# A change to a kernel

A Trainium2 kernel in raw Bass. Each change is traced through the code before it is run; then its result is given, and at the end why.

## The inputs

From the reference program:

~~~python
kernel_name = 'mk_conv_preact_d2_conv_nchw64_r2_425499'
~~~

The reference program's inputs, by name, type and shape:

~~~text
x: float32 [16, 32, 128, 128]
L0_conv_att_w1: float32 [17, 32]
L0_conv_bn_gamma: float32 [17]
L0_conv_bn_beta: float32 [17]
L0_conv_att_w2: float32 [4, 17]
L0_conv_weight: float32 [4, 32, 1, 3, 3]
L0_conv_conv1_w: float32 [32, 32]
L0_conv_conv1_b: float32 [32]
L1_conv_w_hidden: float32 [192, 32]
L1_conv_w_dw: float32 [192, 1, 3, 3]
L1_conv_norm_w: float32 [64]
L1_conv_norm_b: float32 [64]
L1_conv_w_out: float32 [32, 64]
~~~

## The kernel

This version passes the check below. Parts that the changes do not touch are left out, as marked.

~~~python
from contextlib import ExitStack
from itertools import islice
import numpy as np
import concourse.bass as bass
from concourse import mybir
EPS = 1e-5
TEMPERATURE = 30.0
X_SCALE = 256.0
TINY = 1e-30
TABLES = {"tables": (("identity", 128), ("inverse", 128), ("w_out", 64), ("cross_sign", 1)),
          "weights": (("quarter_mean", 128), ("eye", 32), ("w1", 128), ("w2", 4), ("dyn_w", 36), ("conv1", 32),
                      ("conv1_b", 1), ("gamma", 1), ("beta", 1), ("hidden_qk", 32), ("dw_qk", 9), ("hidden_v", 32),
                      ("dw_v", 9), ("norm_w", 1), ("norm_b", 1))}
def constants():
    p = np.arange(128)
    same_channel = (p[:, None] % 32 == p[None, :] % 32).astype(np.float32)
    out = {"identity": np.eye(128, dtype=np.float32), "quarter_mean": same_channel / 4}
    out["eye"] = np.tile(np.eye(32, dtype=np.float32), (4, 1))
    u, v = np.divmod(np.arange(64), 8)
    mirror = 8 * (-u % 8) + -v % 8
    real = np.flatnonzero(mirror == np.arange(64))
    pairs = np.flatnonzero(mirror > np.arange(64))
# ... lines 23 to 27 left out
    for tap in range(9):
# ... lines 29 to 32 left out
    row, tap = np.divmod(np.arange(72), 9)
# ... lines 34 to 36 left out
    out["inverse"] = np.tile(np.concatenate([inverse[0], inverse[1]], axis=1) / 64, (4, 1)).astype(np.float32)
    out["cross_sign"] = np.tile(np.where(np.arange(32) < len(pairs), -1, 1)[:, None], (4, 1)).astype(np.float32)
    return out
def build(nc, t, out):
    f32, f16 = mybir.dt.float32, mybir.dt.float16
    ALU, ACT, X_AXIS = mybir.AluOpType, mybir.ActivationFunctionType, mybir.AxisListType.X
    x = t["x"]
    NB, C, H, W = x.shape
    PIX = H * W
    Q = 4
    QPIX = PIX // Q
    NCH = QPIX // 512
    WP = W + 2
    HALF = H // 2 + 2
    BAND = H // Q + 2
    WIN = 100
    LAST = 2 * NB - 1
    def dram(name, shape, dt):
        return nc.dram_tensor(name, shape, dt, kind="Internal").ap()
# ... lines 56 to 58 left out
    with ctx:
        def sb(name, cols, dt=f32, rows=128):
            return ctx.enter_context(nc.sbuf_tensor(name, [rows, cols], dt))[:, :]
        banks = [ctx.enter_context(nc.psum_tensor(f"bank{i}", [128, 512], f32))[:, :] for i in range(8)]
        def semaphore(name):
            return ctx.enter_context(nc.semaphore(name))
        def positive(value):
            return not isinstance(value, int) or value > 0
        s_small_in = semaphore("small_in")
        s_x_in = [semaphore(f"x_in{s}") for s in range(3)]
        s_x2_out = [semaphore(f"x2_out{s}") for s in range(3)]
        s_pads_stored = semaphore("pads_stored")
        s_xn_out = semaphore("xn_out")
        s_transforms_in = semaphore("transforms_in")
        s_xs_in = [semaphore(f"xs_in{s}") for s in range(3)]
        s_res_in = semaphore("res_in")
        s_out_stored = semaphore("out_stored")
        s_x_edges = semaphore("x_edges")
        s_pads_zero = semaphore("pads_zero")
        s_pool_consts = semaphore("pool_consts")
        s_win_room = semaphore("win_room")
        s_prep = semaphore("prep")
        s_prep_qk = semaphore("prep_qk")
        s_prep_v = semaphore("prep_v")
        s_qk_t = semaphore("qk_t")
        s_v_t = semaphore("v_t")
        s_hidden_hi = semaphore("hidden_hi")
        s_v_hi = semaphore("v_hi")
        s_low_qk = semaphore("low_qk")
        s_low_parts = semaphore("low_parts")
        s_taps_mm = semaphore("taps_mm")
        s_taps = semaphore("taps")
        s_g_mm = semaphore("g_mm")
        s_g_ready = semaphore("g_ready")
        s_st = {k: semaphore(f"st{k}") for k in (1, 2)}
        s_mv = semaphore("mv")
        s_mean_mm = semaphore("mean_mm")
        s_dev = semaphore("dev")
        s_dev_sq = semaphore("dev_sq")
        s_varq = semaphore("varq")
        s_var_mm = semaphore("var_mm")
        s_ve = semaphore("ve")
        s_rstd = semaphore("rstd")
        s_neg_mean = semaphore("neg_mean")
        s_centred = semaphore("centred")
        s_halo_zero = semaphore("halo_zero")
        s_shift1 = semaphore("shift1")
        s_quarter_xn = semaphore("quarter_xn")
        s_pooled_mm = semaphore("pooled_mm")
        s_pooled = semaphore("pooled")
        s_hid_mm = semaphore("hid_mm")
        s_hid = semaphore("hid")
        s_hid_relu = semaphore("hid_relu")
        s_logit_mm = semaphore("logit_mm")
        s_neg_max = semaphore("neg_max")
        s_neg_max_t = semaphore("neg_max_t")
        s_gate_exp = semaphore("gate_exp")
        s_gate_den = semaphore("gate_den")
        s_gate = semaphore("gate")
        s_chan_scale = semaphore("chan_scale")
        s_exps = semaphore("exps")
        s_exp_inv = semaphore("exp_inv")
        s_att = semaphore("att")
        s_att_mm = semaphore("att_mm")
        s_att_all = semaphore("att_all")
        s_agg = semaphore("agg")
        s_taps_w = semaphore("taps_w")
        s_conv_w = semaphore("conv_w")
        s_conv_mm = semaphore("conv_mm")
        s_x2_ready = semaphore("x2_ready")
        s_scale2 = semaphore("scale2")
        s_shift2 = semaphore("shift2")
        s_xh_ready = semaphore("xh_ready")
        s_x2n_ready = semaphore("x2n_ready")
        s_xl_ready = semaphore("xl_ready")
        s_win_ready = semaphore("win_ready")
        s_hidden_mm = semaphore("hidden_mm")
        s_h_ready = semaphore("h_ready")
        s_q_mm = semaphore("q_mm")
        s_q_copied = semaphore("q_copied")
        s_k_mm = semaphore("k_mm")
        s_prod_ready = semaphore("prod_ready")
        s_spectrum = semaphore("spectrum")
        s_inverse_mm = semaphore("inverse_mm")
        s_y_ready = semaphore("y_ready")
        s_pixel_stats = semaphore("pixel_stats")
        s_pixel_mean = semaphore("pixel_mean")
        s_y_centred = semaphore("y_centred")
        s_var_eps = semaphore("var_eps")
        s_root = semaphore("root")
        s_y_norm = semaphore("y_norm")
        s_turned = semaphore("turned")
        s_t_copied = semaphore("t_copied")
        s_v_mm = semaphore("v_mm")
        s_gated = semaphore("gated")
        s_project_mm = semaphore("project_mm")
        s_res_done = semaphore("res_done")
        def at(ap, offset, *dims):
            return bass.AP(tensor=ap.tensor, offset=ap.offset + offset, ap=[ap.ap[0]] + [list(d) for d in dims])
        t_bank, f_bank = banks[4], banks[6]
        ring_banks = banks[0:3]
        q_bank, k_banks = banks[0], banks[1:3]
        v_banks = [banks[3], banks[5], banks[7]]
        inverse_banks, last_inverse_banks = v_banks + [t_bank], ring_banks + [f_bank]
        def i_banks(e):
            return inverse_banks if e < 3 else last_inverse_banks
        taps_banks = [banks[5], banks[6]]
        WORDS = 53200
        arena = sb("arena", WORDS)
        top = [0]
        def take(cols, dt=f32):
            words = cols if dt == f32 else (cols + 1) // 2
            if words >= 16:
                top[0] = -(-top[0] // 16) * 16
            a = arena[:, top[0]:top[0] + words]
            top[0] += words
            assert top[0] <= WORDS, top[0]
            return a if dt == f32 else a.bitcast(dt)
        def take_tables(name):
            pack, first = take(t[name].shape[1]), 0
            for n, cols in TABLES[name]:
                small[n] = pack[:, first:first + cols]
                first += cols
            return pack
        small = {}
        packs = {"tables": take_tables("tables")}
        ident = small["identity"]
        hidden_w = take(128, f16)
        v_w = take(9 * 64, f16)
        powers = take(8)
        tiny = {n: take(c) for n, c in (("v_scale", 1), ("v_shift", 1), ("pixel_stats", 96), ("pixel_mean", 32), ("var_eps", 32), ("rstd", 32))}
        phases = top[0]
        xq = [take(BAND * W) for _ in range(3)]
        x2_1, x2_2 = [take(QPIX) for _ in range(2)]
        conv_w = [take(9 * 32) for _ in range(2)]
        first_image_free = top[0]
        x2_0 = take(QPIX)
# ... lines 196 to 218 left out
        Y = take(64 * 64)
        gated = [take(512) for _ in range(2)]
# ... lines 221 to 228 left out
        def image(b):
            return b if 0 <= b < NB else None
        def psum_of(t, r):
            return banks[r] if t == 0 else banks[(4, 5, 6, 0)[r]]
        PIECES = ((0, 0), (0, 1), (0, 2), (0, 3), (1, 3), (1, 0), (1, 1), (1, 2))
        def columns(k):
            t, r = PIECES[k]
            return slice(1024 * r + 512 * t, 1024 * r + 512 * t + 512)
        @block.sync
        def _(sp):
            def load_x(b, quarters):
                flat = x[b].rearrange("c h w -> c (h w)")
                for q in quarters:
                    first, last = max(q * (H // Q) - 1, 0), min((q + 1) * (H // Q) + 1, H)
                    at_row = first - (q * (H // Q) - 1)
                    sp.dma_start(xq[b % 3][32 * q:32 * q + 32, at_row * W:(at_row + last - first) * W],
                                 flat[:, first * W:last * W]).then_inc(s_x_in[b % 3], 16)
            def store_x2(b):
                rows = x2_d[b].rearrange("ch (r c e) -> ch r c e", r=4, c=4)
                for c in range(4):
                    sp.dma_start(rows[:, :, c, :], x2[b % 3][32 * c:32 * c + 32, :].rearrange("p (r e) -> p r e", r=4)).then_inc(
                        s_x2_out[b % 3], 16)
            def store_xn(b):
                for part, buf in ((0, xh), (1, xl)):
                    rows = xn_d[b, part, :, 1:H + 1, :].rearrange("ch (r c y) w -> ch r c (y w)", r=4, c=4)
                    for c in range(4):
                        sp.dma_start(rows[:, :, c, :], buf[32 * c:32 * c + 32, :].rearrange("p (r e) -> p r e", r=4)).then_inc(
                            s_xn_out, 16)
            def load_transforms():
                for buf, name in ((spectra, "spectra"), (row_mask, "row_mask"), (tap_rows, "tap_rows")):
                    rows, cols = t[name].shape
                    sp.dma_start(buf[0:rows, 0:cols], t[name]).then_inc(s_transforms_in, 16)
            def load_xs(u, paced=True):
                b, half = divmod(u, 2)
                for g in range(4):
                    src = xn_d[b, g % 2, :, half * (H // 2):half * (H // 2) + HALF, :].rearrange("c h w -> c (h w)")
                    sp.dma_start(xs[u % 3][32 * g:32 * g + 32, :], src).then_inc(s_xs_in[u % 3], 16)
                    if paced:
                        sp.wait_ge(s_xs_in[u % 3], 64 * (u // 3) + 16 * (g + 1))
# ... lines 268 to 296 left out
            def image_rows(base, b, half, jr, s):
                first = (half * 8 + 2 * s + jr) * 8 * W
                return base[b, :, half * (PIX // 2):(half + 1) * (PIX // 2)].rearrange(
                    "c (l r) -> c l r", l=2)[:, :, first - half * (PIX // 2):first - half * (PIX // 2) + 8 * W]
            def load_res(u, pair):
                for s in range(2):
                    p0 = 64 * pair + 32 * s
                    sp.dma_start(res[p0:p0 + 32, :].rearrange("p (l r) -> p l r", l=2),
                                 image_rows(x2_d, u // 2, u % 2, pair, s)).then_inc(s_res_in, 16)
            def store_res(u):
                y = out.rearrange("b c h w -> b c (h w)")
                sp.wait_ge(s_res_done, 4 * (u + 1))
                for part in range(4):
                    pair, s = divmod(part, 2)
                    sp.dma_start(image_rows(y, u // 2, u % 2, pair, s),
                                 res[32 * part:32 * part + 32, :].rearrange("p (l r) -> p l r", l=2)).then_inc(s_out_stored, 16)
                    sp.wait_ge(s_out_stored, 64 * u + 16 * (part + 1))
# ... lines 314 to 355 left out
            def roots(u):
                for p in range(8):
                    pool.wait_ge(s_var_eps, 8 * u + p + 1)
                    slot = slice(8 * (p % 4), 8 * (p % 4) + 8)
                    pool.tensor_tensor(tiny["rstd"][:, slot], tiny["var_eps"][:, slot], powers, ALU.pow).then_inc(s_root, 1)
                    pool.wait_ge(s_root, 8 * u + p + 1)
# ... lines 362 to 364 left out
        def _(pe):
# ... lines 366 to 403 left out
            TAPS = ((0, 1), (0, 0), (0, 2), (1, 0), (1, 2), (2, 0), (2, 2), (1, 1), (2, 1))
            def conv_step(b, t, i):
# ... lines 406 to 408 left out
                for r in range(4):
# ... lines 410 to 424 left out
                    if i == 8:
                        mm.then_inc(s_conv_mm, 1)
            def transform_step(step):
                for m in range(16 * step // 18, 16 * (step + 1) // 18):
                    if m % 8 == 0:
                        pe.wait_ge(s_taps, m // 8 + 1)
                    if m > 3:
                        pe.wait_ge(s_g_ready, m - 3)
                    pe.matmul(banks[m % 4], spectra[0:96, 128 * (m % 8):128 * (m % 8) + 128], taps[m // 8][0:96, :],
                              start=True, stop=True).then_inc(s_g_mm, 1)
            pe.wait_ge(s_low_parts, 1)
            for b in range(-1, NB):
# ... lines 437 to 445 left out
            def hidden_group(u, g, ring):
                if g % 4 == 0:
                    pe.wait_ge(s_win_ready, 8 * u + g // 4 + 1)
                if g < 3 and positive(16 * u):
                    pe.wait_ge(s_y_ready, 16 * u - 3 + g)
                if len(ring) == 4 and g == 1:
                    pe.wait_ge(s_x2_ready, NCH * NB)
# ... lines 453 to 455 left out
                for i in range(4):
                    first = (4 * (g % 4) + i) * WIN
                    for low, high in ((0, 64), (64, WIN)):
                        mm = pe.matmul(ring[g % len(ring)][low:high, 128 * i:128 * i + 128], w[:, first + low:first + high], hidden_w,
                                       start=True, stop=True)
                mm.then_inc(s_hidden_mm, 1)
            def v_chunk(u, k, jr, groups, between, middle=None):
                chunk = 2 * k + jr
                if chunk < 3:
                    pe.wait_ge(s_y_ready, 16 * u + 9 + chunk)
                else:
                    pe.wait_ge(s_gated, 8 * u + chunk - 2)
                for tap in range(9):
                    dy, dx = tap // 3, tap % 3
                    for s in range(2):
                        row = 8 * (2 * s + jr) + dy
                        mm = pe.matmul(v_banks[chunk % 3][64 * s:64 * s + 64, :], v_w[:, 64 * tap:64 * tap + 64],
                                       at(xs[u % 3], row * WP + 32 * k + dx, [32 * WP, 2], [WP, 8], [1, 32]),
                                       start=tap == 0, stop=tap == 8)
                    if (tap + 1) * groups // 9 > tap * groups // 9:
                        between()
                    if tap == 2 and middle is not None:
                        middle()
                mm.then_inc(s_v_mm, 1)
            def turn(u, k, jr):
                pe.wait_ge(s_y_norm, 8 * u + 2 * k + jr + 1)
                if k + jr > 0:
                    pe.wait_ge(s_t_copied, 8 * u + 2 * k + jr)
                for i in range(4):
                    tr = pe.transpose(t_bank[:, 128 * i:128 * i + 128],
                                      at(Y, 8 * k + 4 * jr + i, [32, 128]), ident)
                tr.then_inc(s_turned, 1)
            def project(u, k):
                if k > 0:
                    pe.wait_ge(s_res_done, 4 * u + k)
                for jr in range(2):
                    pe.wait_ge(s_gated, 8 * u + 2 * k + jr + 1)
                    mm = pe.matmul(f_bank[64 * jr:64 * jr + 64, :], small["w_out"], gated[jr], start=True, stop=True)
                mm.then_inc(s_project_mm, 1)
            def front(u, tail):
                groups = iter(range(32 if u is not None else 0))
                def hidden(n=1):
                    for g in islice(groups, n):
                        hidden_group(u, g, banks[0:4] if tail is None else ring_banks)
                if tail is None:
                    hidden(8)
                    beside(NB, 5)
                    hidden(8)
                    beside(NB, 7)
                    hidden(16)
                    return
                for k in range(4):
                    v_chunk(tail, k, 1, (8, 5, 4, 3)[k], hidden)
                    if k > 0:
                        project(tail, k - 1)
                    if k > 0:
                        turn(tail, k, 0)
                    if k < 3:
                        v_chunk(tail, k + 1, 0, (5, 4, 3)[k], hidden, None if k > 0 else lambda: turn(tail, 0, 0))
                    if k < 3 or u is None:
                        turn(tail, k, 1)
            def spectral(u, tail):
                def q_octet(m):
                    if positive(8 * u + m):
                        pe.wait_ge(s_q_copied, 8 * u + m)
                    for quad in range(2):
                        for part in range(2):
                            for c in range(4):
                                ch, first = 8 * m + 4 * quad + c, 256 * quad + 128 * part
                                mm = pe.matmul(q_bank[32 * c:32 * c + 32, first:first + 128],
                                               G_q[0:WIN, 64 * ch + 32 * part:64 * ch + 32 * part + 32],
                                               hwin[0:WIN, 128 * ch:128 * ch + 128], start=True, stop=True)
                    mm.then_inc(s_q_mm, 1)
                def k_octet(m):
                    if positive(16 * u + 2 * m - 2):
                        pe.wait_ge(s_prod_ready, 16 * u + 2 * m - 2)
                    for quad in range(2):
                        for part in range(2):
                            for c in range(4):
                                ch, first = 8 * m + 4 * quad + c, 256 * quad + 128 * part
                                mm = pe.matmul(k_banks[m % 2][32 * c:32 * c + 32, first:first + 128],
                                               G_k[0:WIN, 64 * ch + 32 * part:64 * ch + 32 * part + 32],
                                               hwin[0:WIN, 128 * (64 + ch):128 * (64 + ch) + 128], start=True, stop=True)
                    mm.then_inc(s_k_mm, 1)
                def inverse(e):
                    pe.wait_ge(s_spectrum, 8 * u + 2 * e + 2)
                    if 0 < e < 3:
                        pe.wait_ge(s_y_ready, 16 * u + 4 * e)
                    if e == 0 and tail is not None:
                        pe.wait_ge(s_gated, 8 * u)
                        pe.wait_ge(s_t_copied, 8 * u)
                    if e == 3 and tail is not None:
                        pe.wait_ge(s_res_done, 4 * u)
                    for part in range(2):
                        for c in range(4):
                            for lam in range(2):
                                mm = pe.matmul(i_banks(e)[c][64 * lam:64 * lam + 64, 256 * (e % 2):256 * (e % 2) + 256],
                                               small["inverse"][32 * c:32 * c + 32, 64 * part:64 * part + 64],
                                               at(prod[32 * c:32 * c + 32, :], 2048 * (e % 2) + 128 * part + 64 * lam, [512, 4], [1, 64]),
                                               start=part == 0, stop=part == 1)
                    mm.then_inc(s_inverse_mm, 1)
                pe.wait_ge(s_h_ready, 32 * (u + 1))
                q_octet(0)
                if tail is not None:
                    turn(tail, 3, 1)
                for m in range(8):
                    k_octet(m)
                    if m < 7:
                        q_octet(m + 1)
                    if m == 1 and tail is not None:
                        project(tail, 3)
                    if m in (2, 4, 6):
                        inverse(m // 2 - 1)
                v_chunk(u, 0, 0, 0, None)
                inverse(3)
            front(0, None)
# ... lines 572 to 578 left out
        def _(act):
            act.wait_ge(s_qk_t, 1)
            act.activation(dw_t[0:9, :], banks[6][0:9, 128:256], ACT.Copy)
            act.activation(hidden_w, banks[6][:, 0:128], ACT.Copy).then_inc(s_hidden_hi, 1)
            act.wait_ge(s_v_t, 1)
            act.activation(v_w[:, 0:512], banks[7], ACT.Copy)
            act.activation(v_w[:, 512:576], banks[0][:, 0:64], ACT.Copy).then_inc(s_v_hi, 1)
            stats_psum = banks[7]
            def evacuate(b, k):
                if k == 0 and b > 2:
                    act.wait_ge(s_xl_ready, 4 * (b - 2))
                t, r = PIECES[k]
                act.wait_ge(s_conv_mm, NCH * b + (r + 1 if t == 0 else 8))
                act.activation(x2[b % 3][:, columns(k)], psum_of(t, r), ACT.Identity, bias=tiny[f"x2_bias{b % 2}"]).then_inc(s_x2_ready, 1)
            def centre_x(b, i):
                if b is not None:
                    act.wait_ge(s_neg_mean, b + 1)
                    piece = xq[b % 3][:, (0, 9, 17, 25)[i] * W:(9, 17, 25, 34)[i] * W]
                    act.activation(piece, piece, ACT.Identity, bias=tiny["neg_mean"]).then_inc(s_centred, 1)
            def norm(b, i):
                if b is not None:
                    act.wait_ge(s_shift2, b + 1)
                    act.wait_ge(s_x2_out[b % 3], 64 * (b // 3 + 1))
                    piece = x2[b % 3][:, QPIX // 2 * i:QPIX // 2 * (i + 1)]
                    act.activation(piece, piece, ACT.Identity, bias=tiny["shift2"], scale=tiny["scale2"]).then_inc(s_x2n_ready, 1)
            def high(b, i):
                if b is not None:
                    rows = slice(16 * i, 16 * i + 16)
                    act.wait_ge(s_x2n_ready, 2 * b + 1 + i)
                    if b == 0:
                        act.wait_ge(s_pads_stored, 32)
                    if b > 0:
                        act.wait_ge(s_xn_out, 128 * b)
                    act.activation(xh.rearrange("p (h w) -> p h w", w=WP)[:, rows, 1:W + 1],
                                   x2[b % 3].rearrange("p (h w) -> p h w", w=W)[:, rows, :], ACT.Copy).then_inc(s_xh_ready, 1)
            def gate_exp(b):
                if b is not None:
                    act.wait_ge(s_pooled, b + 1)
                    act.activation(tiny["gate_exp"], tiny["pooled"], ACT.Exp, scale=-1.0).then_inc(s_gate_exp, 1)
            def attention_exps(b):
                if b is not None:
                    act.wait_ge(s_neg_max_t, b + 1)
                    act.activation(tiny["exps"][0:1, :], stats_psum[0:1, 8:12], ACT.Exp, scale=1.0 / TEMPERATURE,
                                   bias=tiny["neg_max_t"][0:1, :], accum_out=tiny["exp_sum"][0:1, :]).then_inc(s_exps, 1)
            g_rows = [g.rearrange("p (c m) -> p c m", m=64) for g in (G_k, G_q)]
            def transforms(first, last):
                for i in range(first, last):
                    act.wait_ge(s_g_mm, i + 1)
                    act.activation(g_rows[i // 8][:, :, 8 * (i % 8):8 * (i % 8) + 8], banks[i % 4].rearrange("p (m c) -> p c m", m=8), ACT.Copy).then_inc(s_g_ready, 1)
            for b in range(-1, NB):
                older, prev, here, after = image(b - 2), image(b - 1), image(b), image(b + 1)
# ... lines 630 to 657 left out
            def windows_out(u, g, ring):
                pr, k = g // 4, g % 4
                first = 64 * (pr // 4) + 32 * (pr // 2 % 2) + 8 * k + 4 * (pr % 2)
                act.wait_ge(s_hidden_mm, 32 * u + g + 1)
                act.activation(h_rows[0:WIN, :, first:first + 4],
                               ring[g % len(ring)][0:WIN, :].rearrange("p (i c) -> p c i", i=4), ACT.Copy).then_inc(s_h_ready, 1)
            def turned_out(u, k, jr):
                act.wait_ge(s_turned, 8 * u + 2 * k + jr + 1)
                if k > 0:
                    act.wait_ge(s_project_mm, 4 * u + k)
                for lam in range(2):
                    ins = act.activation(at(gated[jr], 256 * lam, [32, 8], [8, 4], [1, 8]),
                                         at(banks[4], 64 * lam, [8, 8], [128, 4], [1, 8]), ACT.Identity,
                                         bias=tiny["v_shift"], scale=tiny["v_scale"])
                ins.then_inc(s_t_copied, 1)
            def front(u, tail):
                groups = iter(range(32 if u is not None else 0))
                def some(n):
                    for g in islice(groups, n):
                        windows_out(u, g, banks[0:4] if tail is None else ring_banks)
                if tail is None:
                    some(16)
                    norm(NB - 1, 0)
                    norm(NB - 1, 1)
                    some(8)
                    high(NB - 1, 0)
                    some(8)
                    high(NB - 1, 1)
                    act.wait_ge(s_xl_ready, 4 * (NB - 1))
                    return
                for p, groups_before in enumerate((8, 5, 5, 4, 4, 3, 3)):
                    some(groups_before)
                    turned_out(tail, p // 2, p % 2)
                if u is None:
                    turned_out(tail, 3, 1)
            def spectral(u, tail):
                for m in range(8):
                    act.wait_ge(s_q_mm, 8 * u + m + 1)
                    if positive(16 * u + 2 * m - 2):
                        act.wait_ge(s_prod_ready, 16 * u + 2 * m - 2)
                    act.activation(q_sb[m % 2], q_bank, ACT.Copy).then_inc(s_q_copied, 1)
                    if m == 0 and tail is not None:
                        turned_out(tail, 3, 1)
                    if m in (3, 5, 7):
                        inverse_out(u, m // 2 - 1)
                inverse_out(u, 3)
            def inverse_out(u, e):
                if u == 0 and e == 0:
                    act.wait_ge(s_xl_ready, 4 * NB)
                act.wait_ge(s_inverse_mm, 4 * u + e + 1)
                for c in range(4):
                    act.activation(Y_out[:, 16 * e + c:16 * e + 16:4, :, :],
                                   i_banks(e)[c][:, 256 * (e % 2):256 * (e % 2) + 256].rearrange("p (c s j) -> p c s j", s=2, j=32),
                                   ACT.Copy).then_inc(s_y_ready, 1)
            front(0, None)
            spectral(0, None)
# ... lines 714 to 723 left out
        def _(dve):
            T = tiny
            dve.wait_ge(s_small_in, 16 * len(packs))
            dve.memset(T["mv"], 0.0).then_inc(s_prep, 1)
            dve.wait_ge(s_prep, 1)
            dve.tensor_scalar(T["gammas"], small["gamma"], float(1 / np.sqrt(np.float32(1 + EPS))), None, ALU.mult).then_inc(s_prep, 1)
            dve.wait_ge(s_prep, 2)
            dve.tensor_reduce(T["qk_max"], small["hidden_qk"], X_AXIS, ALU.max, apply_absolute_value=True).then_inc(s_prep, 1)
            dve.wait_ge(s_prep, 3)
            dve.tensor_scalar(T["qk_max"], T["qk_max"], TINY, None, ALU.max).then_inc(s_prep, 1)
            dve.wait_ge(s_prep, 4)
            dve.reciprocal(T["qk_inv"], T["qk_max"]).then_inc(s_prep, 1)
            dve.wait_ge(s_prep, 5)
            dve.tensor_scalar(T["qk_back"], T["qk_max"], 1 / X_SCALE, None, ALU.mult).then_inc(s_prep, 1)
            dve.wait_ge(s_prep, 6)
            dve.tensor_scalar(prep_qk.rearrange("p (g c) -> p g c", g=4), small["hidden_qk"].unsqueeze(1).broadcast_to([128, 4, 32]),
                              T["qk_inv"], None, ALU.mult).then_inc(s_prep, 1)
            dve.wait_ge(s_prep, 7)
            dve.tensor_scalar(T["dw_qk_s"], small["dw_qk"], T["qk_back"], None, ALU.mult).then_inc(s_prep_qk, 1)
            dve.wait_ge(s_prep_qk, 1)
            dve.tensor_reduce(T["v_max"], small["hidden_v"], X_AXIS, ALU.max, apply_absolute_value=True).then_inc(s_prep, 1)
            dve.wait_ge(s_prep, 8)
            dve.tensor_scalar(T["v_max"], T["v_max"], TINY, None, ALU.max).then_inc(s_prep, 1)
            dve.wait_ge(s_prep, 9)
            dve.reciprocal(T["v_inv"], T["v_max"]).then_inc(s_prep, 1)
            dve.wait_ge(s_prep, 10)
            dve.tensor_reduce(T["d_max"], small["dw_v"], X_AXIS, ALU.max, apply_absolute_value=True).then_inc(s_prep, 1)
            dve.wait_ge(s_prep, 11)
            dve.tensor_scalar(T["d_max"], T["d_max"], TINY, None, ALU.max).then_inc(s_prep, 1)
# ... lines 753 to 764 left out
            dve.tensor_scalar(T["v_scale"], small["norm_w"], T["v_back"], None, ALU.mult)
            dve.tensor_scalar(T["v_shift"], small["norm_b"], T["v_back"], None, ALU.mult)
            dve.wait_ge(s_hidden_hi, 1)
            dve.tensor_tensor(hidden_w[64:128, :], banks[6][64:128, 0:128], hidden_w[64:128, :], ALU.subtract).then_inc(s_low_qk, 1)
            def low_v():
                dve.wait_ge(s_v_hi, 1)
                dve.tensor_tensor(v_w[64:128, 0:512], banks[7][64:128, :], v_w[64:128, 0:512], ALU.subtract)
                dve.tensor_tensor(v_w[64:128, 512:576], banks[0][64:128, 0:64], v_w[64:128, 512:576], ALU.subtract).then_inc(s_low_parts, 1)
            def mask_taps(i):
                dve.wait_ge(s_taps_mm, i + 1)
                dve.tensor_tensor(taps[i][0:96, :], taps_banks[i][0:96, :], row_mask[0:96, :], ALU.mult).then_inc(s_taps, 1)
            stats_bank = banks[7]
            def first_stats(b, pieces):
                if b is not None:
                    dve.wait_ge(s_x_in[b % 3], 64 * (b // 3 + 1))
                    for k in pieces:
                        dve.bn_stats(st1[:, 6 * k:6 * k + 6], xq[b % 3][:, W + 512 * k:W + 512 * k + 512]).then_inc(s_st[1], 1)
            def second_stats(b, pieces):
                if b is not None:
                    for k in pieces:
                        dve.wait_ge(s_x2_ready, NCH * b + k + 1)
                        dve.bn_stats(st2[:, 6 * k:6 * k + 6], x2[b % 3][:, columns(k)]).then_inc(s_st[2], 1)
            def low(b, i):
                if b is not None:
                    dve.wait_ge(s_xh_ready, 2 * b + 1 + i // 2)
                    rows = slice(8 * i, 8 * i + 8)
                    padded = lambda a: a.rearrange("p (h w) -> p h w", w=WP)[:, rows, 1:W + 1]
                    dve.tensor_tensor(padded(xl), x2[b % 3].rearrange("p (h w) -> p h w", w=W)[:, rows, :], padded(xh),
                                      ALU.subtract).then_inc(s_xl_ready, 1)
            def aggregate(turn, prev, after):
                if prev is not None:
                    dve.wait_ge(s_st[2], NCH * (prev + 1))
                    last = dve.bn_aggr(T["mv"][:, 0:2], st2)
                if after is not None:
                    dve.wait_ge(s_st[1], NCH * (after + 1))
                    last = dve.bn_aggr(T["mv"][:, 2:4], st1)
                last.then_inc(s_mv, 1)
                dve.wait_ge(s_mv, turn)
            def quarter_variance(turn, after):
                dve.wait_ge(s_mean_mm, turn)
                if after is not None:
                    dve.tensor_scalar(T["neg_mean"], stats_bank[:, 1:2], -1.0, None, ALU.mult).then_inc(s_neg_mean, 1)
                    dve.tensor_tensor(T[f"x2_bias{after % 2}"], small["conv1_b"], stats_bank[:, 1:2], ALU.add)
                dve.tensor_copy(T["mean"], stats_bank[:, 0:2])
                dve.tensor_tensor(T["dev"], T["mv"][:, 0:4:2], stats_bank[:, 0:2], ALU.subtract).then_inc(s_dev, 1)
                dve.wait_ge(s_dev, turn)
                dve.tensor_tensor(T["dev_sq"], T["dev"], T["dev"], ALU.mult).then_inc(s_dev_sq, 1)
                dve.wait_ge(s_dev_sq, turn)
                dve.tensor_tensor(T["varq"], T["dev_sq"], T["mv"][:, 1:4:2], ALU.add).then_inc(s_varq, 1)
            def variance_eps(turn):
                dve.wait_ge(s_var_mm, turn)
                dve.tensor_scalar(T["ve"], stats_bank[:, 2:4], EPS, None, ALU.add).then_inc(s_ve, 1)
            def shifts(turn, prev, after):
                dve.wait_ge(s_rstd, turn)
                if prev is not None:
                    dve.tensor_scalar(T["scale2"], T["rstds"][:, 0:1], X_SCALE, None, ALU.mult).then_inc(s_scale2, 1)
                    dve.wait_ge(s_scale2, prev + 1)
                    dve.scalar_tensor_tensor(T["shift2"], T["mean"][:, 0:1], -1.0, T["scale2"], ALU.mult, ALU.mult).then_inc(s_shift2, 1)
                if after is not None:
                    dve.scalar_tensor_tensor(T["shift1"], T["mean"][:, 1:2], -1.0, T["rstds"][:, 1:2], ALU.mult, ALU.mult).then_inc(s_shift1, 1)
                    dve.wait_ge(s_shift1, after + 1)
                    dve.scalar_tensor_tensor(T["quarter_xn"], T["mv"][:, 2:3], T["rstds"][:, 1:2], T["shift1"], ALU.mult,
                                             ALU.add).then_inc(s_quarter_xn, 1)
            def pooled(b):
                if b is not None:
                    dve.wait_ge(s_pooled_mm, b + 1)
                    dve.tensor_copy(T["pooled"], stats_bank[:, 4:5]).then_inc(s_pooled, 1)
            def hidden_layer(b):
                if b is not None:
                    dve.wait_ge(s_hid_mm, b + 1)
                    dve.tensor_scalar(T["hid"], stats_bank[:, 5:6], T["gammas"], small["beta"], ALU.mult, ALU.add).then_inc(s_hid, 1)
                    dve.wait_ge(s_hid, b + 1)
                    dve.tensor_scalar(T["hid_relu"], T["hid"], 0.0, None, ALU.max).then_inc(s_hid_relu, 1)
            def channel_scale(b):
                if b is not None:
                    dve.wait_ge(s_gate_exp, b + 1)
                    dve.tensor_scalar(T["gate_den"], T["gate_exp"], 1.0, None, ALU.add).then_inc(s_gate_den, 1)
                    dve.wait_ge(s_gate_den, b + 1)
                    dve.reciprocal(T["gate"], T["gate_den"]).then_inc(s_gate, 1)
                    dve.wait_ge(s_gate, b + 1)
                    dve.tensor_scalar(T["chan_scale"], T["gate"], T["rstds"][:, 1:2], None, ALU.mult).then_inc(s_chan_scale, 1)
            def logit_max(b):
                if b is not None:
                    dve.wait_ge(s_logit_mm, b + 1)
                    dve.tensor_reduce(T["neg_max"][0:1, :], stats_bank[0:1, 8:12], X_AXIS, ALU.max, negate=True).then_inc(s_neg_max, 1)
                    dve.wait_ge(s_neg_max, b + 1)
                    dve.tensor_scalar(T["neg_max_t"][0:1, :], T["neg_max"][0:1, :], 1.0 / TEMPERATURE, None, ALU.mult).then_inc(s_neg_max_t, 1)
            def attention(b):
                if b is not None:
                    dve.wait_ge(s_exps, b + 1)
                    dve.reciprocal(T["exp_inv"][0:1, :], T["exp_sum"][0:1, :]).then_inc(s_exp_inv, 1)
                    dve.wait_ge(s_exp_inv, b + 1)
                    dve.tensor_scalar(T["att"][0:1, :], T["exps"][0:1, :], T["exp_inv"][0:1, :], None, ALU.mult).then_inc(s_att, 1)
            def weights(b):
# ... lines 859 to 870 left out
                dve.wait_ge(s_chan_scale, b + 1)
                dve.tensor_scalar(agg, agg, T["chan_scale"], None, ALU.mult).then_inc(s_agg, 1)
                dve.wait_ge(s_agg, 5 * b + 5)
                by_tap = conv_w[b % 2].rearrange("p (k o) -> p k o", k=9)
                dve.tensor_tensor(by_tap, small["conv1"].unsqueeze(1).broadcast_to([128, 9, 32]),
                                  agg.unsqueeze(2).broadcast_to([128, 9, 32]), ALU.mult).then_inc(s_taps_w, 1)
                dve.wait_ge(s_taps_w, b + 1)
                middle = conv_w[b % 2][:, 128:160]
                dve.tensor_tensor(middle, middle, small["eye"], ALU.add).then_inc(s_conv_w, 1)
            first_stats(0, range(3))
            low_v()
# ... lines 882 to 910 left out
            def window(u, r):
                if positive(32 * u + 4 * (r - 2)):
                    dve.wait_ge(s_hidden_mm, 32 * u + 4 * (r - 2))
                if r == 0:
                    dve.wait_ge(s_xs_in[u % 3], 64 * (u // 3 + 1))
                dve.tensor_copy(win[(8 * u + r) % 3][:, 0:16 * WIN].rearrange("p (j y x) -> p j y x", y=10, x=10),
                                     at(xs[u % 3], 8 * r * WP, [8, 16], [WP, 10], [1, 10])).then_inc(s_win_ready, 1)
            def pixel_stats(u, p):
                if p == 0:
                    dve.wait_ge(s_y_ready, 16 * (u + 1))
                for s in range(2):
                    for j in range(0, 4, 2):
                        first = 24 * (p % 4) + 12 * s + 3 * j
                        ins = dve.bn_stats(T["pixel_stats"][:, first:first + 6], at(Y, 2048 * s + 4 * p + j, [32, 64], [1, 2]))
                ins.then_inc(s_pixel_stats, 1)
            def variance(u, p):
                dve.wait_ge(s_pixel_stats, 8 * u + p + 1)
                slot = slice(8 * (p % 4), 8 * (p % 4) + 8)
                dve.tensor_scalar(T["var_eps"][:, slot], at(T["pixel_stats"], 24 * (p % 4) + 2, [3, 8]), 1.0 / 64, EPS, ALU.mult,
                                  ALU.add).then_inc(s_var_eps, 1)
                dve.tensor_copy(T["pixel_mean"][:, slot], at(T["pixel_stats"], 24 * (p % 4) + 1, [3, 8])).then_inc(s_pixel_mean, 1)
            def centre(u, p):
                piece = Y4[:, :, :, 4 * p:4 * p + 4]
                dve.wait_ge(s_pixel_mean, 8 * u + p + 1)
                dve.tensor_tensor(piece, piece, over(T["pixel_mean"][:, 8 * (p % 4):8 * (p % 4) + 8]), ALU.subtract).then_inc(s_y_centred, 1)
            def scale(u, p):
                piece = Y4[:, :, :, 4 * p:4 * p + 4]
                dve.wait_ge(s_root, 8 * u + p + 1)
                dve.wait_ge(s_y_centred, 8 * u + p + 1)
                slot = slice(8 * (p % 4), 8 * (p % 4) + 8)
                dve.tensor_tensor(piece, piece, over(T["rstd"][:, slot]), ALU.mult).then_inc(s_y_norm, 1)
            def gate(u, k, jr):
                dve.wait_ge(s_t_copied, 8 * u + 2 * k + jr + 1)
                dve.wait_ge(s_v_mm, 8 * u + 2 * k + jr + 1)
                dve.tensor_tensor(gated[jr], gated[jr], v_banks[(2 * k + jr) % 3], ALU.mult).then_inc(s_gated, 1)
            def residual(u, k):
                dve.wait_ge(s_project_mm, 4 * u + k + 1)
                if k == 0:
                    dve.wait_ge(s_res_in, 64 * (u + 1))
                piece = at(res, 32 * k, [1024, 2], [W, 8], [1, 32])
                dve.tensor_tensor(piece, banks[6].rearrange("p (l r w) -> p l r w", l=2, r=8), piece, ALU.add).then_inc(s_res_done, 1)
            def front(u, tail):
                rows = iter(range(3, 8) if u is not None else ())
                def windows(n=1):
                    for r in islice(rows, n):
                        window(u, r)
                if tail is None:
                    second_stats(NB - 1, range(4, NCH))
                    aggregate(NB + 2, NB - 1, None)
                    windows(1)
                    quarter_variance(NB + 2, None)
                    variance_eps(NB + 2)
                    shifts(NB + 2, NB - 1, None)
                    windows(4)
                    for i in range(4):
                        low(NB - 1, i)
                    return
                pixel_stats(tail, 0)
                variance(tail, 0)
                centre(tail, 0)
                pixel_stats(tail, 1)
                variance(tail, 1)
                scale(tail, 0)
                windows()
                centre(tail, 1)
                pixel_stats(tail, 2)
                variance(tail, 2)
                scale(tail, 1)
                windows()
                for p in range(8):
                    if p < 5:
                        pixel_stats(tail, p + 3)
                        variance(tail, p + 3)
                    if p > 0:
                        windows()
                    if p < 7 or u is None:
                        gate(tail, p // 2, p % 2)
                    if p < 6:
                        centre(tail, p + 2)
                        scale(tail, p + 2)
                    if p in (2, 4, 6):
                        residual(tail, p // 2 - 1)
            def spectrum(u, m):
                first = 1024 * (m % 4)
                dve.wait_ge(s_prod_ready, 16 * u + 2 * m + 2)
                dve.scalar_tensor_tensor(at(prod, first, [512, 2], [1, 128]), at(prod, first + 384, [512, 2], [1, 128]),
                                         small["cross_sign"], at(prod, first, [512, 2], [1, 128]), ALU.mult, ALU.add)
                dve.tensor_tensor(at(prod, first + 128, [512, 2], [1, 128]), at(prod, first + 128, [512, 2], [1, 128]),
                                  at(prod, first + 256, [512, 2], [1, 128]), ALU.add).then_inc(s_spectrum, 1)
            def spectral(u, tail):
                for n in range(16):
# ... lines 1002 to 1008 left out
                    dve.tensor_tensor(prod[:, first:first + 512].rearrange("p (a b x) -> p a b x", a=2, b=2),
                                      at(k_banks[m % 2], 256 * quad, [128, 2], [0, 2], [1, 128]),
                                      at(q_sb[m % 2], 256 * quad, [0, 2], [128, 2], [1, 128]), ALU.mult).then_inc(s_prod_ready, 1)
                    if quad == 1:
                        spectrum(u, m)
                    if n == 1 and tail is not None:
                        gate(tail, 3, 1)
                    if n == 3 and tail is not None:
                        residual(tail, 3)
                if u < LAST:
                    for r in range(3):
                        window(u + 1, r)
            dve.wait_ge(s_win_room, 3)
            for r in range(3):
# ... lines 1023 to 1030 left out
def kernel(**inputs):
# ... lines 1032 to 1034 left out
    def padded(v, rows):
        return np.pad(v, ((0, rows - v.shape[0]), (0, 0)))
    def column(v):
        return v.reshape(-1, 1)
    hidden, dw = a["L1_conv_w_hidden"], a["L1_conv_w_dw"].reshape(192, 9)
    w_out = a["L1_conv_w_out"].T
    zero = np.zeros_like(w_out)
    dyn = a["L0_conv_weight"].reshape(4, 32, 3, 3)
    arrays = {
# ... lines 1044 to 1046 left out
        "dyn_w": np.tile(dyn.transpose(1, 0, 2, 3).reshape(32, 36), (4, 1)),
        "conv1": np.tile(a["L0_conv_conv1_w"].T, (4, 1)),
        "conv1_b": np.tile(column(a["L0_conv_conv1_b"]), (4, 1)),
# ... lines 1050 to 1052 left out
        "hidden_v": np.tile(hidden[128:], (2, 1)), "dw_v": np.tile(dw[128:], (2, 1)),
        "norm_w": np.tile(column(a["L1_conv_norm_w"]), (2, 1)), "norm_b": np.tile(column(a["L1_conv_norm_b"]), (2, 1)),
# ... lines 1055 to 1061 left out
    t = {n: nc.dram_tensor(f"{n}_in", v.shape, mybir.dt.from_np(v.dtype), kind="ExternalInput").ap() for n, v in arrays.items()}
    out = nc.dram_tensor("out", a["x"].shape, mybir.dt.float32, kind="ExternalOutput").ap()
# ... lines 1064 to 1067 left out
~~~

## The check

Each version is built for the chip and then run in the instruction-level simulator with its race detector on. The run must end, and the outputs must be finite and agree with the reference within bounds. A version can fail by a data race, a semaphore race, a deadlock, NaN or inf, wrong values, a read of memory that it has not written, or a refusal by the build. The simulator fills memory that was never written with NaN and refuses most reads of bytes that still belong to an earlier tile.

## Change 1, to the kernel above

~~~diff
--- before.py
+++ after.py
@@ -142,7 +142,6 @@
         s_inverse_mm = semaphore("inverse_mm")
         s_y_ready = semaphore("y_ready")
         s_pixel_stats = semaphore("pixel_stats")
-        s_pixel_mean = semaphore("pixel_mean")
         s_y_centred = semaphore("y_centred")
         s_var_eps = semaphore("var_eps")
         s_root = semaphore("root")
@@ -155,11 +154,12 @@
         s_res_done = semaphore("res_done")
         def at(ap, offset, *dims):
             return bass.AP(tensor=ap.tensor, offset=ap.offset + offset, ap=[ap.ap[0]] + [list(d) for d in dims])
-        t_bank, f_bank = banks[4], banks[6]
+        t_bank = banks[4]
         ring_banks = banks[0:3]
         q_bank, k_banks = banks[0], banks[1:3]
-        v_banks = [banks[3], banks[5], banks[7]]
-        inverse_banks, last_inverse_banks = v_banks + [t_bank], ring_banks + [f_bank]
+        v_banks = [banks[3], banks[5], banks[7], banks[6], banks[5], banks[7], banks[3], banks[5]]
+        f_banks = [banks[3], banks[6], banks[7], banks[6]]
+        inverse_banks, last_inverse_banks = v_banks[:3] + [t_bank], ring_banks + [f_banks[3]]
         def i_banks(e):
             return inverse_banks if e < 3 else last_inverse_banks
         taps_banks = [banks[5], banks[6]]
@@ -186,7 +186,7 @@
         hidden_w = take(128, f16)
         v_w = take(9 * 64, f16)
         powers = take(8)
-        tiny = {n: take(c) for n, c in (("v_scale", 1), ("v_shift", 1), ("pixel_stats", 96), ("pixel_mean", 32), ("var_eps", 32), ("rstd", 32))}
+        tiny = {n: take(c) for n, c in (("v_scale", 1), ("v_shift", 1), ("pixel_stats", 96), ("var_eps", 32), ("rstd", 32))}
         phases = top[0]
         xq = [take(BAND * W) for _ in range(3)]
         x2_1, x2_2 = [take(QPIX) for _ in range(2)]
@@ -463,13 +463,17 @@
                 chunk = 2 * k + jr
                 if chunk < 3:
                     pe.wait_ge(s_y_ready, 16 * u + 9 + chunk)
+                elif chunk == 3:
+                    pe.wait_ge(s_y_ready, 16 * (u + 1))
+                elif chunk == 6:
+                    pe.wait_ge(s_res_done, 4 * u + 1)
                 else:
                     pe.wait_ge(s_gated, 8 * u + chunk - 2)
                 for tap in range(9):
                     dy, dx = tap // 3, tap % 3
                     for s in range(2):
                         row = 8 * (2 * s + jr) + dy
-                        mm = pe.matmul(v_banks[chunk % 3][64 * s:64 * s + 64, :], v_w[:, 64 * tap:64 * tap + 64],
+                        mm = pe.matmul(v_banks[chunk][64 * s:64 * s + 64, :], v_w[:, 64 * tap:64 * tap + 64],
                                        at(xs[u % 3], row * WP + 32 * k + dx, [32 * WP, 2], [WP, 8], [1, 32]),
                                        start=tap == 0, stop=tap == 8)
                     if (tap + 1) * groups // 9 > tap * groups // 9:
@@ -486,11 +490,13 @@
                                       at(Y, 8 * k + 4 * jr + i, [32, 128]), ident)
                 tr.then_inc(s_turned, 1)
             def project(u, k):
-                if k > 0:
-                    pe.wait_ge(s_res_done, 4 * u + k)
+                if k in (1, 2):
+                    pe.wait_ge(s_gated, 8 * u + 2 * k + 2)
+                if k == 3:
+                    pe.wait_ge(s_res_done, 4 * u + 2)
                 for jr in range(2):
                     pe.wait_ge(s_gated, 8 * u + 2 * k + jr + 1)
-                    mm = pe.matmul(f_bank[64 * jr:64 * jr + 64, :], small["w_out"], gated[jr], start=True, stop=True)
+                    mm = pe.matmul(f_banks[k][64 * jr:64 * jr + 64, :], small["w_out"], gated[jr], start=True, stop=True)
                 mm.then_inc(s_project_mm, 1)
             def front(u, tail):
                 groups = iter(range(32 if u is not None else 0))
@@ -544,6 +550,7 @@
                     if e == 0 and tail is not None:
                         pe.wait_ge(s_gated, 8 * u)
                         pe.wait_ge(s_t_copied, 8 * u)
+                        pe.wait_ge(s_res_done, 4 * u - 1)
                     if e == 3 and tail is not None:
                         pe.wait_ge(s_res_done, 4 * u)
                     for part in range(2):
@@ -562,7 +569,7 @@
                     k_octet(m)
                     if m < 7:
                         q_octet(m + 1)
-                    if m == 1 and tail is not None:
+                    if m == 2 and tail is not None:
                         project(tail, 3)
                     if m in (2, 4, 6):
                         inverse(m // 2 - 1)
@@ -685,7 +692,7 @@
                     high(NB - 1, 1)
                     act.wait_ge(s_xl_ready, 4 * (NB - 1))
                     return
-                for p, groups_before in enumerate((8, 5, 5, 4, 4, 3, 3)):
+                for p, groups_before in enumerate((7, 6, 5, 4, 4, 3, 3)):
                     some(groups_before)
                     turned_out(tail, p // 2, p % 2)
                 if u is None:
@@ -928,11 +935,11 @@
                 slot = slice(8 * (p % 4), 8 * (p % 4) + 8)
                 dve.tensor_scalar(T["var_eps"][:, slot], at(T["pixel_stats"], 24 * (p % 4) + 2, [3, 8]), 1.0 / 64, EPS, ALU.mult,
                                   ALU.add).then_inc(s_var_eps, 1)
-                dve.tensor_copy(T["pixel_mean"][:, slot], at(T["pixel_stats"], 24 * (p % 4) + 1, [3, 8])).then_inc(s_pixel_mean, 1)
             def centre(u, p):
                 piece = Y4[:, :, :, 4 * p:4 * p + 4]
-                dve.wait_ge(s_pixel_mean, 8 * u + p + 1)
-                dve.tensor_tensor(piece, piece, over(T["pixel_mean"][:, 8 * (p % 4):8 * (p % 4) + 8]), ALU.subtract).then_inc(s_y_centred, 1)
+                dve.wait_ge(s_pixel_stats, 8 * u + p + 1)
+                mean = at(T["pixel_stats"], 24 * (p % 4) + 1, [12, 2], [0, 64], [3, 4])
+                dve.tensor_tensor(piece, piece, mean, ALU.subtract).then_inc(s_y_centred, 1)
             def scale(u, p):
                 piece = Y4[:, :, :, 4 * p:4 * p + 4]
                 dve.wait_ge(s_root, 8 * u + p + 1)
@@ -942,13 +949,13 @@
             def gate(u, k, jr):
                 dve.wait_ge(s_t_copied, 8 * u + 2 * k + jr + 1)
                 dve.wait_ge(s_v_mm, 8 * u + 2 * k + jr + 1)
-                dve.tensor_tensor(gated[jr], gated[jr], v_banks[(2 * k + jr) % 3], ALU.mult).then_inc(s_gated, 1)
+                dve.tensor_tensor(gated[jr], gated[jr], v_banks[2 * k + jr], ALU.mult).then_inc(s_gated, 1)
             def residual(u, k):
                 dve.wait_ge(s_project_mm, 4 * u + k + 1)
                 if k == 0:
                     dve.wait_ge(s_res_in, 64 * (u + 1))
                 piece = at(res, 32 * k, [1024, 2], [W, 8], [1, 32])
-                dve.tensor_tensor(piece, banks[6].rearrange("p (l r w) -> p l r w", l=2, r=8), piece, ALU.add).then_inc(s_res_done, 1)
+                dve.tensor_tensor(piece, f_banks[k].rearrange("p (l r w) -> p l r w", l=2, r=8), piece, ALU.add).then_inc(s_res_done, 1)
             def front(u, tail):
                 rows = iter(range(3, 8) if u is not None else ())
                 def windows(n=1):
@@ -978,13 +985,13 @@
                 scale(tail, 1)
                 windows()
                 for p in range(8):
+                    if p < 7 or u is None:
+                        gate(tail, p // 2, p % 2)
                     if p < 5:
                         pixel_stats(tail, p + 3)
                         variance(tail, p + 3)
                     if p > 0:
                         windows()
-                    if p < 7 or u is None:
-                        gate(tail, p // 2, p % 2)
                     if p < 6:
                         centre(tail, p + 2)
                         scale(tail, p + 2)
@@ -1013,7 +1020,7 @@
                         spectrum(u, m)
                     if n == 1 and tail is not None:
                         gate(tail, 3, 1)
-                    if n == 3 and tail is not None:
+                    if n == 5 and tail is not None:
                         residual(tail, 3)
                 if u < LAST:
                     for r in range(3):
~~~

### Trace

1. Hunks in order.
- `s_pixel_mean` removed.
- `f_bank` removed. `v_banks` becomes eight entries, 3,5,7,6,5,7,3,5. `f_banks` is 3,6,7,6. The inverse banks stay 3,5,7,4 and 0,1,2,6.
- `tiny["pixel_mean"]` (32 words) removed.
- `v_chunk`: new waits for chunks 3 and 6, bank by chunk.
- `project`: new waits and banks.
- `inverse(0)`: extra wait `s_res_done, 4 * u - 1`.
- `project(tail, 3)` moves from m=1 to m=2.
- ACT group counts 8,5 become 7,6.
- `variance` loses the copy, and `centre` reads `pixel_stats` directly.
- `gate` and `residual` use the new banks.
- `gate` moves to the head of the DVE loop.
- `residual(tail, 3)` moves from n=3 to n=5.

2. Does each v chunk find its bank free?
- Chunks 0, 1, 2 wait for `s_y_ready` 16u+9, +10, +11, the e=2 evacuations of banks 3, 5, 7.
- Chunk 3 uses bank 6, last filled by inverse e=3, c=3, whose ACT copy is increment 16u+16; `pe.wait_ge(s_y_ready, 16 * (u + 1))` covers it.
- Chunk 4 uses bank 5 after chunk 1: `s_gated` 8u+2.
- Chunk 5 uses bank 7 after chunk 2: 8u+3.
- Chunk 6 uses bank 3 after chunk 0 and project 0: `s_res_done` 4u+1 is residual 0, bank 3's last reader.
- Chunk 7 uses bank 5 after chunk 4: 8u+5.
All eight have their last reader covered.

3. Does `project` overwrite a live v chunk?
- k=0, bank 3: its first matmul waits for `s_gated` 8u+1, so chunk 0 is consumed.
- k=1, bank 6 holds chunk 3: the wait is 8u+4, its gate.
- k=2, bank 7 holds chunk 5: the wait is 8u+6, its gate. The wait precedes both halves, so the jr=0 half is not early.
- k=3, bank 6 after residual 1: `s_res_done` 4u+2.
Closed by the values themselves.

4. Next unit's inverses. `inverse(0)` writes banks 3, 5, 7, 4. Last readers in the tail are gate 6 (bank 3), gate 7 (bank 5), residual 2 (bank 7) and ACT's turned copy (bank 4). The waits are `s_gated` 8u, `s_res_done` 4u-1 = 4(u-1)+3, and `s_t_copied` 8u. The third residual increment is exactly residual 2. `inverse(3)` writes bank 6 after `s_res_done` 4u, residual 3. For u=0 there is no tail and the skipped waits have nothing to cover. The Trainium skill's PSUM page makes any two engines in one bank and quadrant a collision; each cross-engine reuse above carries a wait.

5. Can ACT's 7,6 split stall? In PE's `front`, chunk 1 issues groups 0..7. Chunk 2 with groups=5 calls `between` at taps 1,3,5,7,8, and `middle` runs at tap 2. So `turn(tail, 0, 0)` follows group 8. Group 8 reuses ring bank 2, last held by group 5; ACT has drained 0..6 first. Its exact wait is in the left-out part of `hidden_group`, but the bank needs only group 5. Counts still total 7+6+5+4+4+3+3 = 32.

6. Can the earlier `gate` deadlock DVE against PE? Windows r=0..2 come from the previous spectral phase, r=3,4 before the loop.
- p=0: gate 0 needs `s_t_copied` 8u+1; the turn needs `s_y_norm` 1 (scale 0 done) and group 8 needs window 2.
- p=1: gate 1 needs groups up to 12, window 3, and scale 1. Both are done.
- p=2: gate 2 needs groups to 17 (window 4), project 0 (`s_gated` 8u+2, from p=1) and scale 2 (done at p=0).
- p=3: gate 3 needs groups to 21, window 5 (p=1), scale 3 (p=1).
- p=4: gate 4 needs groups to 25, window 6 (p=2), project 1 with `s_gated` 8u+4 (p=3), scale 4 (p=2).
- p=5: gate 5 needs group 28, window 7 (p=3), chunk 6's `s_res_done` 4u+1 (residual 0, end of p=2), scale 5 (p=3).
- p=6: gate 6 needs chunk 7's `s_gated` 8u+5 (p=4), project 2 with 8u+6 (p=5), scale 6 (p=4).
- p=7 with u None: `turn` 7 needs scale 7, done at p=5.
No cycle. Window r=7 waits for `s_hidden_mm` 32u+20, reached within chunk 4, which needs only gate 1.

7. Moves in `spectral`. PE at m=2: k_octet(2), q_octet(3), project 3, inverse(0). q_octet(3) needs `s_q_copied` 8u+3, so ACT's m=2, which needs `s_prod_ready` 16u+2. Project 3 needs gate 7, issued at n=1, and residual 1. DVE n=5 needs k_octet(2) and ACT's m=2, both before project 3. Residual 3 then needs project 3, which waits for nothing later than n=5. `inverse(0)` needs spectrum m=1, at n=3. Acyclic.

8. Are `gated` buffers overwritten while project 3 reads, now that it is later? ACT's next `turned_out(·, 0, ·)` waits for `s_turned`, raised by PE transposes issued later. The TensorE page states matmuls start and complete in program order, so project 3 has read by then. Within a unit, `s_project_mm` 4u+k covers reuse.

9. `centre` on `pixel_stats`. Each `bn_stats` writes six words at 24(p%4)+12s+3j for two interleaved pixels, so means sit at +1, stride 3 over four pixels and 12 over s. The view `[12, 2], [0, 64], [3, 4]` yields 2×64×4, the same eight words that the copy's `[3, 8]` took. `Y4`'s definition is left out, but the `bn_stats` reads show s stride 2048, channel stride 32, pixel stride 1, consistent with it. Three free dimensions, fp32, both inputs in SBUF on all 128 partitions: legal, and no quadrant mismatch.
The read follows `s_pixel_stats` 8u+p+1, on the last of four in-order writes. That takes the place of the wait on `s_pixel_mean`.

10. Is the slot rewritten during `centre`'s read? `pixel_stats(p+4)` reuses the slot at loop trip p+1. `scale(p)`, at or before trip p-2 or in the prologue, waits for `s_y_centred` 8u+p+1, so `centre(p)` has completed. `var_eps` reuse is likewise behind `scale`'s `s_root` wait.

11. `res`: `store_res` waits for `s_res_done` 4(u+1), so the later residual 3 still precedes the store. The loads' guards are partly left out. SBUF use only shrinks. Left-out uses of `f_bank` cannot be judged.

12. Weighing: no printed line leaves a hazard. The riskiest new access is project 0 and then chunk 6 in bank 3, closed by `pe.wait_ge(s_res_done, 4 * u + 1)`; next is bank 7 under `inverse(0)`, closed by `4 * u - 1`. The forecast is a pass.

Verdict before the run: it passes the check (chance of passing: 90 in 100).

### Result

The version passed the check. It also gave the right result on a Trainium2 chip.

## Why change 1 passed

A near version failed with a data race:

~~~text
PsumBankConflict: PSUM bank conflict (core 0): PE WRITE(bank6) and the earlier DVE READ(bank6) both use PSUM bank 6, partitions 0-31, and nothing orders them: the earlier instruction is DVE instruction #950 and engine PE is only synchronized with DVE instructions through #946.
Prior Instruction I-41464 : DVE TensorTensor wait:S[v_mm]>=4 out=[dt.float32@arena_set+26976:[[53200, 128], [1, 512]]] in=[dt.float32@arena_set+26976:[[53200, 128], [1, 512]], dt.float32@bank6_set:[[512, 128], [1, 512]]] op=AluOpType.mult  update:S[gated]++1
[cut]
~~~

From that version to this one:

~~~diff
--- before.py
+++ after.py
@@ -491,4 +491,6 @@
                 tr.then_inc(s_turned, 1)
             def project(u, k):
+                if k in (1, 2):
+                    pe.wait_ge(s_gated, 8 * u + 2 * k + 2)
                 if k == 3:
                     pe.wait_ge(s_res_done, 4 * u + 2)
~~~

The tight place is that v chunks and projections now share PSUM banks. `v_banks[3]` and `f_banks[1]` are both bank 6; `v_banks[5]` and `f_banks[2]` are both bank 7. `project(u, 1)` writes partitions 0-63 of bank 6 in its jr=0 half. The loop wait alone is then `s_gated` 8u+3, the gate of chunk 2. The gate of chunk 3, which still reads bank 6, is increment 8u+4.

The added `pe.wait_ge(s_gated, 8 * u + 2 * k + 2)` asks for 8u+4 at k=1 before either half, and for 8u+6 at k=2, the gate of chunk 5 in bank 7.

The near version lacks this line. Its message names a DVE multiply with `wait:S[v_mm]>=4` reading bank 6: `gate(0, 1, 1)`, #950. PE was synchronized only through #946. By the printed DVE order that is likely the copy of `window(1, 6)`, which PE waits for at group 24; the gate of chunk 2 lies further back, ten DVE compute instructions before #950. The PE write is likely the jr=0 matmul of `project(0, 1)`. The k=2 case was not run separately.

The rule is in the message, and the PSUM page agrees: different engines on one bank and quadrant must be ordered. The kernel before the change kept `f_bank`, bank 6, out of `v_banks`, so projections could not meet a v gate.

The trace in hindsight. The forecast was right. Step 3 decided it: it gave 8u+4 and 8u+6 and noted that "The wait precedes both halves, so the jr=0 half is not early", which is the fault of the near version.

Step 6 has one false statement: chunk 4 "needs only gate 1". Ahead of it on the PE queue stands `turn(tail, 1, 0)`, which waits for `s_y_norm` 8u+3, so scale 2 is needed too. That is done at p=0, and the conclusion stands.

Step 12 ranked bank 3 and `inverse(0)` as the riskiest places and left out the wait that the near version shows to be needed. Steps 5, 9 and 11 leaned on left-out lines: the waits in `hidden_group`, `Y4`, and the `res` loads with other uses of `f_bank`. The pass settles these for this check's run.

To carry over. When a change lets a matmul result reuse a PSUM bank that VectorE still reads for another chunk, compare the wait ahead of the first partial write with the increment of that bank's last reader, not with the wait for the matmul's own operand.
